# A change to a kernel

A Trainium2 kernel in raw Bass. Each change is traced through the code before it is run; then its result is given, and at the end why.

## The inputs

From the reference program:

~~~python
kernel_name = 'mk_adj_resnorm_d4_adj_r2_7f3ae9'
~~~

The reference program's inputs, by name, type and shape:

~~~text
x: float32 [8, 1500, 64]
adj: float32 [8, 1500, 1500]
L0_gnn_kernel: float32 [4, 64, 16]
L0_gnn_attention_kernel: float32 [4, 64, 16]
L0_gnn_attention_kernel_2: float32 [4, 64, 16]
L0_gnn_bias: float32 [1, 1, 4, 16]
L2_gnn_weight: float32 [64, 64]
L2_gnn_bias: float32 [64]
~~~

## The kernel

This version passes the check below.

~~~python
import concourse.bass as bass
from concourse import mybir
from contextlib import ExitStack
B, N, F = 8, 1500, 64
H, D = 4, 16
P = 125
NT = N // P
ST = 4
NS = NT // ST
C = ST * P
NG = B * NS
TPS = H * ST
TPG = NS * TPS
UPG = NS * H
RS, LS, NGS = 2, 3, 6
VW = 32
TERMS = [(0, 0), (0, 1), (0, 2), (1, 0), (1, 1), (2, 0)]
KS = len(TERMS) * D
BIG = 2.0 ** 30
FLOOR = -1.0e6
EPS = 1e-5
CONSTS = 14
LINKS = 5 + 4 * 5 + 3 * 2 + 3
STEPS = {2: [("divide",)], 3: [("residual",)], 4: [("centre",)], 5: [("variance",)], 6: [("scale", 0)], 8: [("low", 0)],
         14: [("centre",)], 15: [("variance",)], 17: [("scale", 1)], 19: [("low", 1)],
         25: [("centre",)], 26: [("variance",)], 29: [("scale", 2)], 31: [("low", 2)],
         41: [("centre",)], 42: [("variance",)], 45: [("scale", 3)]}
X_HIGH = [7, 18, 30]
DEGREES_AT = 37
def masked_by_pe(i):
    return False
def adj_resnorm(nc, x, adj, wv, wself, wother, bias0, w2, bias2, out):
    f32, bf16, f16, f8 = mybir.dt.float32, mybir.dt.bfloat16, mybir.dt.float16, mybir.dt.float8e4
    ALU, ACT, AX = mybir.AluOpType, mybir.ActivationFunctionType, mybir.AxisListType
    x_v = x.rearrange("b (s i k) f -> b i s k f", i=P, k=ST)
    out_v = out.rearrange("b (s i k) f -> b i s k f", i=P, k=ST)
    adj_v = adj.rearrange("b (s i k) m -> b s k i m", i=P, k=ST)
    ctx = ExitStack()
    with ctx:
        def sb(name, shape, dt):
            return ctx.enter_context(nc.sbuf_tensor(name, shape, dt))
        def sem(name):
            return ctx.enter_context(nc.semaphore(name))
        A = sb("A", [P, ST, N], bf16)
        A8 = sb("A8", [P, NT, N], f8)
        NEG = sb("NEG", [P, NGS, N], bf16)
        AT = sb("AT", [P, NS, N, ST], f8)
        FS = sb("FS", [KS, H, C], bf16)
        FO = sb("FO", [KS, H, N], bf16)
        R = sb("R", [P, RS, N], f32)
        L = sb("L", [P, LS, N], f32)
        PT = sb("PT", [P, 2, NT, C], f32)
        V = sb("V", [P, NT, H, D + 1], f32)
        VN = sb("VN", [P, NT, H, D], f32)
        XT = sb("XT", [F, C], f32)
        PARTS = sb("PARTS", [128, 3, N], bf16)
        REST = sb("REST", [128, C], f32)
        YT = sb("YT", [128, C], f32)
        O4 = sb("O4", [128, C], f32)
        OS = sb("OS", [P, NT, H, D + 1], f32)
        XIN = sb("XIN", [P, NT, F], f32)
        XR = sb("XR", [P, NT, F], f32)
        X = sb("X", [P, NT, F], f32)
        Y = sb("Y", [P, NT, F], f32)
        XP = sb("XP", [P, NT, 2 * F], f16)
        SQ = XP[:, :, :].rearrange("p t f -> p (t f)").bitcast(f32).rearrange("p (t f) -> p t f", f=F)
        DEG = sb("DEG", [P, NT], f32)
        RDEN = sb("RDEN", [P, NT], f32)
        RSUM = sb("RSUM", [P, NT, H], f32)
        MEAN = sb("MEAN", [P, NT], f32)
        RSTD = sb("RSTD", [P, NT], f32)
        CMAX = sb("CMAX", [P, 4, 3], f32)
        RMAX = sb("RMAX", [P, 4], f32)
        SHIFT = sb("SHIFT", [P, 4], f32)
        WV = sb("WV", [F, H, D], f32)
        WA = sb("WA", [F, 2, H, D], f32)
        WW = sb("WW", [128, 2, F], f32)
        B0 = sb("B0", [P, F], f32)
        B2 = sb("B2", [P, F], f32)
        ID = sb("ID", [128, 128], f32)
        IDB = sb("IDB", [128, 128], bf16)
        E4 = sb("E4", [128, D + 1], f32)
        NHALF = sb("NHALF", [P, NT], f32)
        SP_ = ctx.enter_context(nc.psum_tensor("SP_", [128, 3, 512], f32))
        TP = ctx.enter_context(nc.psum_tensor("TP", [128, 3, 512], f32))
        M0 = ctx.enter_context(nc.psum_tensor("M0", [128, 512], f32))
        M1 = ctx.enter_context(nc.psum_tensor("M1", [128, 512], f32))
        weights_in = sem("weights_in")
        const_ok = sem("const_ok")
        x_in = sem("x_in")
        xr_in = sem("xr_in")
        a_in = [sem(f"a_in{k}") for k in range(ST)]
        fs_in = [sem(f"fs_in{h}") for h in range(H)]
        fo_in = [sem(f"fo_in{h}") for h in range(H)]
        a8_ready = sem("a8_ready")
        neg_ready = sem("neg_ready")
        scores = sem("scores")
        relus = sem("relus")
        bank_free = sem("bank_free")
        rmax_ok = sem("rmax_ok")
        shift_ok = sem("shift_ok")
        l_ready = sem("l_ready")
        turned = sem("turned")
        exps = sem("exps")
        v_ready = sem("v_ready")
        pv_done = sem("pv_done")
        o4_ready = sem("o4_ready")
        ot_done = sem("ot_done")
        os_kept = sem("os_kept")
        m1_filled = sem("m1_filled")
        m1_read = sem("m1_read")
        hi_ready = sem("hi_ready")
        mid_ready = sem("mid_ready")
        lo_ready = sem("lo_ready")
        dve_seq = sem("dve_seq")
        deg_ok = sem("deg_ok")
        rden_ok = sem("rden_ok")
        var_ok = sem("var_ok")
        rstd_ok = sem("rstd_ok")
        x_ready = sem("x_ready")
        xh_ready = sem("xh_ready")
        xp_ready = sem("xp_ready")
        stored = sem("stored")
        stood = {e: sem(f"stood_{e}") for e in ("pe", "act", "dve", "pool")}
        block = ctx.enter_context(nc.Block())
        def three(ap):
            return ap.rearrange("p (a c) -> p a c", a=3)
        LAYER_AT = [(0 * TPS + 8, 0), (1 * TPS + 3, 1), (2 * TPS + 3, 2)]
        LATE = [(t - 7, ("AT", t)) for t in range(7, NT)]
        LAYERS = [(at + 2 * c + d, (kind, l, c)) for at, l in LAYER_AT for c in range(3) for d, kind in enumerate("YW")]
        NEXT = [(14, ("XT", 0)), (15, ("FE", 0)), (16, ("FT", 0)), (25, ("XT", 1)), (26, ("FE", 1)), (27, ("FT", 1)),
                (30, ("XT", 2)), (31, ("FE", 2)), (32, ("FT", 2))]
        EARLY = [(41 + t, ("AT", t)) for t in range(7)]
        FULL = sorted(LATE + LAYERS + NEXT + EARLY)
        FIRST = sorted(NEXT + EARLY)
        LAST = sorted(LATE + LAYERS)
        PRE = [("XT", 0), ("FE", 0), ("FT", 0), ("XT", 1), ("FE", 1), ("FT", 1), ("XT", 2), ("FE", 2), ("FT", 2)]
        assert len({at for at, _ in FULL}) == len(FULL) and FULL[-1][0] == TPG - 1
        def task_number(b, tasks, task):
            n = [x for _, x in tasks].index(task)
            if tasks is FIRST:
                return len(PRE) + n
            return (b - 1) * len(FULL) + (len(PRE) + len(FIRST) + n)
        def tasks_of(b, kind):
            return {"first": FIRST, "full": FULL, "last": LAST}[kind]
        NF = len(TERMS)
        @block.sync
        def _(sp):
            def load_parts(dst, sem_, side, h, cols):
                for n, pair in enumerate(TERMS):
                    sp.dma_start(dst[n * D:(n + 1) * D],
                                 PARTS[side * F + h * D:side * F + (h + 1) * D, pair[side], cols]).then_inc(sem_, 16)
            def load_x(dst, b, sem_):
                sp.dma_start(dst[:, :, :].rearrange("p (s k) f -> p s k f", k=ST), x_v[b]).then_inc(sem_, 16)
            def store(b):
                sp.wait_ge(x_ready, b * 4 + 4)
                sp.dma_start(out_v[b], X[:, :, :].rearrange("p (s k) f -> p s k f", k=ST)).then_inc(stored, 16)
            def graph(b, layers):
                for s in range(NS):
                    if s == 1:
                        if layers:
                            sp.wait_ge(dve_seq, (b - 1) * LINKS + 5)
                        load_x(XR, b, xr_in)
                    for h in range(H):
                        sp.wait_ge(scores, b * (3 * TPG) + 3 * (s * TPS + ST * h + ST))
                        if s == NS - 1:
                            if h == 0:
                                sp.wait_ge(lo_ready, b * 3 + 6)
                            load_parts(FO[:, h, :], fo_in[h], 1, h, slice(0, N))
                        sn = (s + 1) % NS
                        load_parts(FS[:, h, :], fs_in[h], 0, h, slice(sn * C, (sn + 1) * C))
                        if s == NS - 1 and h == 0:
                            load_x(XIN, (b + 2) % B, x_in)
                if layers:
                    store(b - 1)
            sp.sem_inc(stored, 16)
            load_x(XIN, 0, x_in)
            sp.dma_start(WV[:, :, :], wv.rearrange("h f o -> f h o")).then_inc(weights_in, 16)
            sp.dma_start(WA[:, 0, :, :], wself.rearrange("h f o -> f h o")).then_inc(weights_in, 16)
            sp.dma_start(WA[:, 1, :, :], wother.rearrange("h f o -> f h o")).then_inc(weights_in, 16)
            sp.dma_start(WW[0:F, 1, :], w2).then_inc(weights_in, 16)
            sp.dma_start(WW[F:2 * F, 1, :], w2).then_inc(weights_in, 16)
            sp.dma_start(B0[:, :], bias0.rearrange("a b h o -> (a b h o)").partition_broadcast(P)).then_inc(weights_in, 16)
            sp.dma_start(B2[:, :], bias2.partition_broadcast(P)).then_inc(weights_in, 16)
            sp.wait_ge(lo_ready, 3)
            for h in range(H):
                load_parts(FO[:, h, :], fo_in[h], 1, h, slice(0, N))
                load_parts(FS[:, h, :], fs_in[h], 0, h, slice(0, C))
            load_x(XIN, 1, x_in)
            graph(0, False)
            with sp.Fori(1, B) as b:
                graph(b, True)
            store(B - 1)
            for h in range(H):
                sp.wait_ge(fs_in[h], 16 * NF * (NG + 1))
                sp.wait_ge(fo_in[h], 16 * NF * (B + 1))
            sp.wait_ge(x_in, 16 * (B + 2))
            sp.wait_ge(xr_in, 16 * B)
            sp.wait_ge(stored, 16 * B + 16)
        @block.gpsimd
        def _(pool):
            made = [0]
            def const(ins):
                ins.then_inc(const_ok, 1)
                made[0] += 1
                pool.wait_ge(const_ok, made[0])
            for t in (ID, IDB, E4):
                const(nc.gpsimd.memset(t[:, :], 0.0))
            const(nc.gpsimd.memset(WW[:, 0, :], 0.0))
            const(nc.gpsimd.memset(NHALF[:, :], -0.5))
            const(nc.gpsimd.memset(V[:, :, :, D:D + 1], 1.0))
            def ones(ap, base, cols):
                const(nc.gpsimd.affine_select(out=ap, in_=ap, compare_op=ALU.not_equal, fill=1.0, base=-base,
                                              pattern=[[-1, cols]], channel_multiplier=1))
            ones(ID[:, :], 0, 128)
            ones(IDB[:, :], 0, 128)
            for c in range(4):
                ones(E4[:, :], VW * c, D + 1)
            for c in range(2):
                ones(WW[:, 0, :], F * c, F)
            assert made[0] == CONSTS
            def load(b, s, k):
                pool.dma_start(A[:, k, :], adj_v[b, s, k]).then_inc(a_in[k], 16)
            def negate(t, k):
                nc.gpsimd.tensor_scalar(NEG[:, t % NGS, :].rearrange("p (s k i) -> p s i k", k=ST, i=P),
                                        A[:, k, :].rearrange("p (s i k) -> p s i k", i=P, k=ST),
                                        -1.0, BIG, ALU.add, ALU.mult).then_inc(neg_ready, 1)
            def power(n):
                pool.wait_ge(var_ok, n + 1)
                nc.gpsimd.tensor_tensor(RSTD[:, :], RSTD[:, :], NHALF[:, :], ALU.pow).then_inc(rstd_ok, 1)
            def graph(b, layers):
                for s in range(NS):
                    g = b * NS + s
                    t0 = (s + 1) % NS * ST
                    for k in range(ST):
                        pool.wait_ge(a8_ready, g * ST + k + 1)
                        pool.wait_ge(neg_ready, g * ST + k + 1)
                        load(b if s + 1 < NS else (b + 1) % B, (s + 1) % NS, k)
                    if layers and s == 0:
                        power((b - 1) * 4)
                    for k in range(2):
                        pool.wait_ge(a_in[k], g * 16 + 32).then_inc(stood["pool"], 1)
                        negate(t0 + k, k)
                    if layers and s > 0:
                        power((b - 1) * 4 + s + 1)
                    for k in range(2, ST):
                        pool.wait_ge(a_in[k], g * 16 + 32)
                        pool.wait_ge(bank_free, b * (3 * TPG) + 3 * (s * TPS + TPS - ST + k - 2) + 3 + 3).then_inc(stood["pool"], 1)
                        negate(t0 + k, k)
                    if layers and s == 0:
                        power((b - 1) * 4 + 1)
            for k in range(ST):
                load(0, 0, k)
            for k in range(ST):
                pool.wait_ge(a_in[k], 16)
                negate(k, k)
            graph(0, False)
            with pool.Fori(1, B) as b:
                graph(b, True)
            for n in range(4):
                power((B - 1) * 4 + n)
            for k in range(ST):
                pool.wait_ge(a_in[k], 16 * (NG + 1))
        @block.tensor
        def _(pe):
            pe.wait_ge(weights_in, 7 * 16)
            pe.wait_ge(const_ok, CONSTS)
            def score(b, j):
                s, i = divmod(j % TPG, TPS)
                h, k = divmod(i, ST)
                g = b * NS + j // TPS
                if k == 0:
                    pe.wait_ge(fs_in[h], g * (16 * NF) + 16 * NF)
                    if s == 0:
                        pe.wait_ge(fo_in[h], b * (16 * NF) + 16 * NF * (j // TPG + 1))
                pe_mask = masked_by_pe(i)
                if pe_mask and h <= 1:
                    pe.wait_ge(neg_ready, g * ST + k + 1)
                for c in range(3):
                    pe.wait_ge(bank_free, b * (3 * TPG) + 3 * j + c + 1)
                    ins = nc.tensor.matmul(SP_[:P, c, 0:C], FS[:, h, k * P:(k + 1) * P], FO[:, h, c * C:(c + 1) * C],
                                           start=True, stop=not pe_mask)
                    if pe_mask:
                        ins = nc.tensor.matmul(SP_[:P, c, 0:C], IDB[:P, :P],
                                               NEG[:, (s * ST + k) % NGS, c * C:(c + 1) * C], start=False, stop=True)
                    ins.then_inc(scores, 1)
            def turn(b, j):
                pe.wait_ge(l_ready, b * TPG + j + 1 + RS)
                pe.wait_ge(exps, b * TPG + j + 1)
                for m in range(NT):
                    last = nc.tensor.transpose(TP[:P, m // 4, m % 4 * P:(m % 4 + 1) * P],
                                               L[:, j % LS, m * P:(m + 1) * P], ID[:P, :P])
                last.then_inc(turned, 1)
            def weigh(b, u):
                h = u % H
                pe.wait_ge(exps, b * TPG + ST * u + ST + 1)
                pe.wait_ge(os_kept, b * UPG + u + 1)
                if u == 0:
                    pe.wait_ge(v_ready, b + 1)
                for r in range(3):
                    for c in range(4):
                        last = nc.tensor.matmul(M0[VW * c:VW * c + D + 1, 0:C], V[:, 3 * c + r, h, :],
                                                PT[:, h % 2, 3 * c + r, :], start=(r == 0), stop=(r == 2))
                last.then_inc(pv_done, 1)
            def gather(b, u):
                pe.wait_ge(o4_ready, b * UPG + u + 1)
                for k in range(ST):
                    last = nc.tensor.matmul(M0[:P, k * VW:k * VW + D + 1], O4[:, k * P:(k + 1) * P], E4[:, :],
                                            start=True, stop=True)
                last.then_inc(ot_done, 1)
            def m1_task(b, n, task):
                if task[0] == "AT":
                    t = task[1]
                    pe.wait_ge(rden_ok, (b if t < 7 else b - 1) + 1)
                elif task[0] == "Y":
                    pe.wait_ge(xp_ready, (b - 1) * 3 + task[1] + 1)
                elif task[0] == "XT":
                    pe.wait_ge(x_in, b * 16 + 32)
                pe.wait_ge(m1_read, n + 1).then_inc(stood["pe"], 1)
                fill_m1(task).then_inc(m1_filled, 1)
            def fill_m1(task):
                kind, c = task[0], task[-1]
                if kind == "AT":
                    words = A8[:, c, :].bitcast(f32)
                    for q in range(NS):
                        last = nc.tensor.transpose(M1[:P, q * P:(q + 1) * P], words[:, q * P:(q + 1) * P], ID[:P, :P])
                elif kind == "Y":
                    for m in range(NT):
                        last = nc.tensor.matmul(M1[:, 0:C], XP[:, m, :], AT[:, m // ST, c * C:(c + 1) * C, m % ST],
                                                start=(m == 0), stop=(m == NT - 1))
                elif kind == "W":
                    for k in range(ST):
                        last = nc.tensor.matmul(M1[:P, k * F:(k + 1) * F], YT[:, k * P:(k + 1) * P],
                                                WW[:, 1 if task[1] == 1 else 0, :], start=True, stop=True)
                elif kind == "XT":
                    for k in range(ST):
                        last = nc.tensor.transpose(M1[:F, k * P:(k + 1) * P], XIN[:, ST * c + k, :], ID[:P, :P])
                elif kind == "FE":
                    for k in range(ST):
                        last = nc.tensor.matmul(M1[:P, k * F:(k + 1) * F], XT[:, k * P:(k + 1) * P],
                                                WV[:, :, :].rearrange("f h o -> f (h o)"), start=True, stop=True)
                else:
                    last = nc.tensor.matmul(M1[:, 0:C], WA[:, :, :, :].rearrange("f s h o -> f (s h o)"), XT[:, :],
                                            start=True, stop=True)
                return last
            pe.wait_ge(x_in, 16)
            for n, task in enumerate(PRE):
                pe.wait_ge(m1_read, n + 1)
                fill_m1(task).then_inc(m1_filled, 1)
            score(0, 0)
            score(0, 1)
            def graph(b, kind):
                tasks = tasks_of(b, kind)
                at = dict(tasks)
                for j in range(TPG):
                    if kind != "last":
                        score(b, j + 2)
                        turn(b, j)
                    if j % ST == 0 and (kind != "first" or j) and (kind != "last" or j == 0):
                        weigh(b, j // ST - 1) if j else weigh(b - 1, UPG - 1)
                    if j % ST == 1 and (kind != "first" or j > 1) and (kind != "last" or j == 1):
                        gather(b, j // ST - 1) if j > 1 else gather(b - 1, UPG - 1)
                    if j in at:
                        m1_task(b, task_number(b, tasks, at[j]), at[j])
            graph(0, "first")
            with pe.Fori(1, B) as b:
                graph(b, "full")
            graph(B, "last")
        @block.scalar
        def _(act):
            def relu(b, j):
                act.wait_ge(l_ready, b * TPG + j + 1)
                for c in range(3):
                    act.wait_ge(scores, b * (3 * TPG) + 3 * j + c + 1)
                    nc.scalar.activation(R[:, j % RS, c * C:(c + 1) * C], SP_[:P, c, 0:C], ACT.Relu,
                                         scale=4.0).then_inc(relus, 1)
            def expo(b, j):
                h, k = j // ST % H, j % ST
                act.wait_ge(turned, b * TPG + j + 1 + LS)
                nc.scalar.activation(PT[:, h % 2, :, k * P:(k + 1) * P].rearrange("p (a m) n -> p a m n", a=3),
                                     TP[:P, :, 0:C].rearrange("p a (m n) -> p a m n", m=4), ACT.Exp,
                                     scale=0.05).then_inc(exps, 1)
            def take(b, u):
                act.wait_ge(pv_done, b * UPG + u + 1)
                nc.scalar.activation(O4[:, :], M0[:, 0:C], ACT.Copy).then_inc(o4_ready, 1)
            def narrow(b, g, t):
                act.wait_ge(a_in[t % ST], g * 16 + 16).then_inc(stood["act"], 1)
                nc.scalar.activation(A8[:, t, :], A[:, t % ST, :], ACT.Copy, accum_out=DEG[:, t:t + 1],
                                     saturate=False).then_inc(a8_ready, 1)
            def values(b):
                nc.scalar.activation(V[:, :, :, 0:D], VN[:, :, :, :], ACT.Copy).then_inc(v_ready, 1)
            def read_m1(n, task):
                kind, c = task[0], task[-1]
                act.wait_ge(m1_filled, n + 1)
                if kind == "XT":
                    ins = nc.scalar.activation(XT[:, :], M1[:F, 0:C], ACT.Copy)
                elif kind == "FE":
                    ins = nc.scalar.activation(VN[:, ST * c:ST * (c + 1), :, :],
                                               M1[:P, 0:ST * F].rearrange("p (t h o) -> p t h o", h=H, o=D), ACT.Copy)
                else:
                    ins = nc.scalar.activation(YT[:, :], M1[:, 0:C], ACT.Copy)
                ins.then_inc(m1_read, 1)
            def high(n, c):
                act.wait_ge(m1_filled, n + 1)
                nc.scalar.activation(PARTS[:, 0, c * C:(c + 1) * C], M1[:, 0:C], ACT.Copy).then_inc(hi_ready, 1)
            def middle(n, c):
                act.wait_ge(m1_read, n + 2)
                nc.scalar.activation(PARTS[:, 1, c * C:(c + 1) * C], REST[:, :], ACT.Copy).then_inc(mid_ready, 1)
            def graph(b, kind):
                tasks = tasks_of(b, kind)
                at = dict(tasks)
                for j in range(TPG):
                    if kind != "last":
                        relu(b, j + 2)
                    if j % ST == 1 and (kind != "first" or j > 1) and (kind != "last" or j == 1):
                        take(b, j // ST - 1) if j > 1 else take(b - 1, UPG - 1)
                    task = at.get(j - 1)
                    if task and task[0] in ("XT", "FE", "Y"):
                        read_m1(task_number(b, tasks, task), task)
                    if task and task[0] == "FT":
                        if task[1] == NS - 1:
                            for h in (2, 3):
                                act.wait_ge(fs_in[h], b * (NS * 16 * NF) + NS * 16 * NF)
                        high(task_number(b, tasks, task), task[1])
                    task = at.get(j - 3)
                    if task and task[0] == "FT":
                        middle(task_number(b, tasks, task), task[1])
                    if j in X_HIGH and kind != "first":
                        act.wait_ge(x_ready, (b - 1) * 4 + X_HIGH.index(j) + 1)
                        nc.scalar.activation(XP[:, :, 0:F], X[:, :, :], ACT.Copy).then_inc(xh_ready, 1)
                    if kind != "last":
                        if j == 2:
                            act.wait_ge(m1_read, (len(PRE) if kind == "first" else task_number(b, tasks, LATE[0][1])) + 1)
                            values(b)
                        if j % TPS in (11, 12, 13, 14):
                            t = (j // TPS + 1) % NS * ST + j % TPS - 11
                            if j // TPS == NS - 1:
                                act.wait_ge(rden_ok, b + 1)
                                act.wait_ge(m1_filled, task_number(b, tasks, ("AT", t)) + 1)
                            narrow(b, b * NS + j // TPS + 1, t)
                        expo(b, j)
            for c in range(3):
                for d, kind in enumerate(("XT", "FE")):
                    read_m1(3 * c + d, (kind, c))
                high(3 * c + 2, c)
                middle(3 * c + 2, c)
            for t in range(ST):
                narrow(0, 0, t)
            relu(0, 0)
            relu(0, 1)
            graph(0, "first")
            with act.Fori(1, B) as b:
                graph(b, "full")
            graph(B, "last")
        @block.vector
        def _(dve):
            dve.sem_inc(bank_free, 3)
            dve.sem_inc(l_ready, RS)
            dve.sem_inc(turned, LS)
            dve.sem_inc(exps, 1)
            dve.sem_inc(m1_read, 1)
            nc.vector.memset(M0[:, :], 0.0).then_inc(os_kept, 1)
            dve.wait_ge(weights_in, 7 * 16)
            dve.wait_ge(const_ok, CONSTS)
            def mask(b, j, c):
                s, i = divmod(j % TPG, TPS)
                h, k = divmod(i, ST)
                if c == 0:
                    dve.wait_ge(turned, b * TPG + j + 1)
                    if h == 0:
                        dve.wait_ge(neg_ready, (b * NS + j // TPS) * ST + k + 1)
                dve.wait_ge(relus, b * (3 * TPG) + 3 * j + c + 1).then_inc(stood["dve"], 1)
                if masked_by_pe(i):
                    in1 = R[:, j % RS, c * C:(c + 1) * C]
                else:
                    in1 = NEG[:, (s * ST + k) % NGS, c * C:(c + 1) * C]
                nc.vector.tensor_tensor_reduce(out=L[:, j % LS, c * C:(c + 1) * C], in0=SP_[:P, c, 0:C],
                                               in1=in1, scale=1.0, scalar=FLOOR, op0=ALU.add, op1=ALU.max,
                                               accum_out=CMAX[:, j % 4, c:c + 1]).then_inc(bank_free, 1)
            def row_max(b, j):
                dve.wait_ge(bank_free, b * (3 * TPG) + 3 * j + 3 + 3)
                nc.vector.tensor_reduce(RMAX[:, j % 4:j % 4 + 1], CMAX[:, j % 4, :], AX.X, ALU.max).then_inc(rmax_ok, 1)
            def shift(b, j):
                dve.wait_ge(rmax_ok, b * TPG + j + 1)
                m = RMAX[:, j % 4:j % 4 + 1]
                if masked_by_pe(j % TPS):
                    nc.vector.tensor_copy(SHIFT[:, j % 4:j % 4 + 1], m).then_inc(shift_ok, 1)
                else:
                    nc.vector.scalar_tensor_tensor(out=SHIFT[:, j % 4:j % 4 + 1], in0=m, scalar=5.0, in1=m,
                                                   op0=ALU.mult, op1=ALU.max).then_inc(shift_ok, 1)
            def leaky(b, j):
                dve.wait_ge(shift_ok, b * TPG + j + 1)
                row, m = L[:, j % LS, :], SHIFT[:, j % 4:j % 4 + 1]
                if masked_by_pe(j % TPS):
                    nc.vector.tensor_scalar(row, row, m, None, ALU.subtract).then_inc(l_ready, 1)
                else:
                    nc.vector.scalar_tensor_tensor(out=row, in0=row, scalar=m, in1=R[:, j % RS, :],
                                                   op0=ALU.subtract, op1=ALU.add).then_inc(l_ready, 1)
            def keep(b, u):
                s, h = divmod(u, H)
                dve.wait_ge(ot_done, b * UPG + u + 1)
                nc.vector.tensor_copy(OS[:, s * ST:(s + 1) * ST, h, :],
                                      M0[:P, 0:ST * VW].rearrange("p (k o) -> p k o", k=ST)[:, :, 0:D + 1]).then_inc(os_kept, 1)
            def keep_adj(n, t):
                dve.wait_ge(m1_filled, n + 1)
                words = AT[:, :, :, :].rearrange("p q n k -> p (q n k)").bitcast(f32).rearrange("p (q n) -> p q n", q=NS)
                nc.vector.tensor_copy(words[:, :, t * P:(t + 1) * P],
                                      M1[:P, 0:NS * P].rearrange("p (q n) -> p q n", q=NS)).then_inc(m1_read, 1)
            def rest(hi, c):
                if not isinstance(hi, int) or hi > 1:
                    dve.wait_ge(lo_ready, hi - 1)
                dve.wait_ge(hi_ready, hi)
                nc.vector.tensor_tensor(REST[:, :], M1[:, 0:C], PARTS[:, 0, c * C:(c + 1) * C],
                                        ALU.subtract).then_inc(m1_read, 1)
            def low(mid, c):
                dve.wait_ge(mid_ready, mid)
                nc.vector.tensor_tensor(PARTS[:, 2, c * C:(c + 1) * C], REST[:, :], PARTS[:, 1, c * C:(c + 1) * C],
                                        ALU.subtract).then_inc(lo_ready, 1)
            bc3 = [P, NT, F]
            y3, x3 = Y[:, :, :], X[:, :, :]
            def degrees(b):
                dve.wait_ge(a8_ready, b * NT + NT)
                nc.vector.tensor_scalar(DEG[:, :], DEG[:, :], 1.0, None, ALU.add).then_inc(deg_ok, 1)
                dve.wait_ge(deg_ok, b + 1)
                nc.vector.reciprocal(RDEN[:, :], DEG[:, :]).then_inc(rden_ok, 1)
            class Layers:
                def __init__(self, b):
                    self.base, self.b, self.n = (b - 1) * LINKS, b - 1, 0
                def link(self, make):
                    if self.n:
                        dve.wait_ge(dve_seq, self.base + self.n).then_inc(stood["dve"], 1)
                    make().then_inc(dve_seq, 1)
                    self.n += 1
                def divide(self):
                    dve.wait_ge(os_kept, self.b * UPG + UPG + 1)
                    self.link(lambda: nc.vector.tensor_scalar(RSUM[:, :, :], OS[:, :, :, D], 1e-30, None, ALU.max))
                    self.link(lambda: nc.vector.reciprocal(RSUM[:, :, :], RSUM[:, :, :]))
                    self.link(lambda: nc.vector.tensor_tensor(
                        y3.rearrange("p t (h o) -> p (t h) o", h=H), OS[:, :, :, 0:D].rearrange("p t h o -> p (t h) o"),
                        RSUM[:, :, :].rearrange("p t h -> p (t h)").unsqueeze(2).to_broadcast([P, NT * H, D]), ALU.mult))
                def residual(self):
                    self.link(lambda: nc.vector.tensor_tensor(y3, y3, B0[:, :].unsqueeze(1).to_broadcast(bc3), ALU.add))
                    dve.wait_ge(xr_in, self.b * 16 + 16)
                    self.link(lambda: nc.vector.scalar_tensor_tensor(out=y3, in0=y3, scalar=0.0, in1=XR[:, :, :],
                                                                     op0=ALU.max, op1=ALU.add))
                def centre(self):
                    self.link(lambda: nc.vector.tensor_reduce(MEAN[:, :], y3, AX.X, ALU.add))
                    self.link(lambda: nc.vector.tensor_scalar(MEAN[:, :], MEAN[:, :], 1.0 / F, None, ALU.mult))
                    self.link(lambda: nc.vector.tensor_tensor(y3, y3, MEAN[:, :].unsqueeze(2).to_broadcast(bc3), ALU.subtract))
                def variance(self):
                    self.link(lambda: nc.vector.tensor_tensor(SQ, y3, y3, ALU.mult))
                    self.link(lambda: nc.vector.tensor_reduce(RSTD[:, :], SQ, AX.X, ALU.add))
                    dve.wait_ge(dve_seq, self.base + self.n).then_inc(stood["dve"], 1)
                    nc.vector.tensor_scalar(RSTD[:, :], RSTD[:, :], 1.0 / F, EPS, ALU.mult, ALU.add).then_inc(var_ok, 1)
                def scale(self, l):
                    dve.wait_ge(rstd_ok, self.b * 4 + l + 1)
                    if l == 0:
                        dve.wait_ge(stored, self.b * 16 + 16)
                    nc.vector.tensor_tensor(x3, y3, RSTD[:, :].unsqueeze(2).to_broadcast(bc3), ALU.mult).then_inc(x_ready, 1)
                def x_low(self, l):
                    dve.wait_ge(xh_ready, self.b * 3 + l + 1)
                    nc.vector.tensor_tensor(XP[:, :, F:2 * F], x3, XP[:, :, 0:F], ALU.subtract).then_inc(xp_ready, 1)
                def add_up(self, n, l, c):
                    dve.wait_ge(m1_filled, n + 1).then_inc(stood["dve"], 1)
                    ps = M1[:P, 0:ST * F].rearrange("p (t f) -> p t f", f=F)
                    y, xx = Y[:, ST * c:ST * (c + 1), :], X[:, ST * c:ST * (c + 1), :]
                    if l < 2:
                        ins = nc.vector.tensor_tensor(y, ps, xx, ALU.add)
                    else:
                        ins = nc.vector.scalar_tensor_tensor(out=y, in0=ps, scalar=0.5, in1=xx, op0=ALU.is_gt, op1=ALU.add)
                    ins.then_inc(m1_read, 1)
                    dve.wait_ge(m1_read, n + 2).then_inc(stood["dve"], 1)
                    cols = [P, ST, F]
                    if l == 0 and c == 0:
                        dve.wait_ge(rden_ok, self.b + 1).then_inc(stood["dve"], 1)
                    if l == 0:
                        r = RDEN[:, ST * c:ST * (c + 1)].unsqueeze(2).to_broadcast(cols)
                        self.link(lambda: nc.vector.tensor_tensor(y, y, r, ALU.mult))
                        self.link(lambda: nc.vector.tensor_tensor(y, y, xx, ALU.add))
                    if l == 1:
                        self.link(lambda: nc.vector.tensor_tensor(y, y, B2[:, :].unsqueeze(1).to_broadcast(cols), ALU.add))
            def graph(b, kind):
                tasks = tasks_of(b, kind)
                at = dict(tasks)
                lay = Layers(b) if kind != "first" else None
                for j in range(TPG):
                    if kind != "last":
                        mask(b, j + 1, 0)
                        row_max(b, j)
                        mask(b, j + 1, 1)
                        shift(b, j)
                    if j % ST == 2 and (kind != "first" or j > 2) and (kind != "last" or j == 2):
                        keep(b, j // ST - 1) if j > 2 else keep(b - 1, UPG - 1)
                    task = at.get(j - 1)
                    if j == 0 and kind == "full":
                        n = (b - 1) * len(FULL) + (len(PRE) + len(FIRST)) - 1
                        keep_adj(n, 6)
                    elif j == 0 and kind == "last":
                        keep_adj((b - 1) * len(FULL) + (len(PRE) + len(FIRST)) - 1, 6)
                    if task and task[0] == "AT":
                        keep_adj(task_number(b, tasks, task), task[1])
                    if task and task[0] == "W":
                        lay.add_up(task_number(b, tasks, task), task[1], task[2])
                    task = at.get(j - 2)
                    if task and task[0] == "FT":
                        rest(b * 3 + 3 + task[1] + 1, task[1])
                    task = at.get(j - 4)
                    if task and task[0] == "FT":
                        low(b * 3 + 3 + task[1] + 1, task[1])
                    if lay:
                        for step in STEPS.get(j, ()):
                            STEP_OF[step[0]](lay, *step[1:])
                    if kind != "last":
                        if j == DEGREES_AT:
                            degrees(b)
                        mask(b, j + 1, 2)
                        leaky(b, j)
                if lay:
                    assert lay.n == LINKS, lay.n
            STEP_OF = {"divide": Layers.divide, "residual": Layers.residual, "centre": Layers.centre,
                            "variance": Layers.variance, "scale": Layers.scale, "low": Layers.x_low}
            for c in range(3):
                rest(c + 1, c)
                low(c + 1, c)
            for c in range(3):
                mask(0, 0, c)
            graph(0, "first")
            with dve.Fori(1, B) as b:
                graph(b, "full")
            graph(B, "last")
_INS = ['x', 'adj', 'L0_gnn_kernel', 'L0_gnn_attention_kernel', 'L0_gnn_attention_kernel_2', 'L0_gnn_bias',
        'L2_gnn_weight', 'L2_gnn_bias']
def kernel(**inputs):
    import numpy as _np
    import concourse.bacc as _bacc
    from concourse import mybir as _mybir
    from concourse.bass_utils import run_bass_kernel_spmd as _run
    nc = _bacc.Bacc("TRN2", target_bir_lowering=False, num_devices=1)
    arrays, args = {}, []
    for name in _INS:
        a = _np.ascontiguousarray(inputs[name])
        arrays[f"in_{name}_dram"] = a
        args.append(nc.dram_tensor(f"in_{name}_dram", a.shape, _mybir.dt.from_np(a.dtype), kind="ExternalInput").ap())
    out = nc.dram_tensor("out_0_dram", (B, N, F), _mybir.dt.float32, kind="ExternalOutput").ap()
    adj_resnorm(nc, *args, out)
    r = _run(nc, [arrays], core_ids=[0])
    return r.results[0]["out_0_dram"]
~~~

## The check

Each version is built for the chip and then run in the instruction-level simulator with its race detector on. The run must end, and the outputs must be finite and agree with the reference within bounds. A version can fail by a data race, a semaphore race, a deadlock, NaN or inf, wrong values, a read of memory that it has not written, or a refusal by the build. The simulator fills memory that was never written with NaN and refuses most reads of bytes that still belong to an earlier tile.

## Change 1, to the kernel above

~~~diff
--- before.py
+++ after.py
@@ -12,7 +12,7 @@
 TPS = H * ST
 TPG = NS * TPS
 UPG = NS * H
-RS, LS, NGS = 2, 3, 6
+RS, LS, NGS = 3, 3, 6
 VW = 32
 TERMS = [(0, 0), (0, 1), (0, 2), (1, 0), (1, 1), (2, 0)]
 KS = len(TERMS) * D
@@ -21,12 +21,14 @@
 EPS = 1e-5
 CONSTS = 14
 LINKS = 5 + 4 * 5 + 3 * 2 + 3
-STEPS = {2: [("divide",)], 3: [("residual",)], 4: [("centre",)], 5: [("variance",)], 6: [("scale", 0)], 8: [("low", 0)],
-         14: [("centre",)], 15: [("variance",)], 17: [("scale", 1)], 19: [("low", 1)],
-         25: [("centre",)], 26: [("variance",)], 29: [("scale", 2)], 31: [("low", 2)],
-         41: [("centre",)], 42: [("variance",)], 45: [("scale", 3)]}
-X_HIGH = [7, 18, 30]
+STEPS = {3: [("divide",)], 4: [("residual",)], 5: [("centre",)], 6: [("variance",)], 8: [("scale", 0)], 10: [("low", 0)],
+         16: [("centre",)], 17: [("variance",)], 19: [("scale", 1)], 21: [("low", 1)],
+         28: [("centre",)], 29: [("variance",)], 31: [("scale", 2)], 33: [("low", 2)],
+         42: [("centre",)], 43: [("variance",)], 45: [("scale", 3)]}
+X_HIGH = [9, 20, 32]
 DEGREES_AT = 37
+AT0, ATN = 42, 6
+NARROW_AT = [11, 27, 44]
 def masked_by_pe(i):
     return False
 def adj_resnorm(nc, x, adj, wv, wself, wother, bias0, w2, bias2, out):
@@ -59,7 +61,6 @@
         O4 = sb("O4", [128, C], f32)
         OS = sb("OS", [P, NT, H, D + 1], f32)
         XIN = sb("XIN", [P, NT, F], f32)
-        XR = sb("XR", [P, NT, F], f32)
         X = sb("X", [P, NT, F], f32)
         Y = sb("Y", [P, NT, F], f32)
         XP = sb("XP", [P, NT, 2 * F], f16)
@@ -88,7 +89,6 @@
         weights_in = sem("weights_in")
         const_ok = sem("const_ok")
         x_in = sem("x_in")
-        xr_in = sem("xr_in")
         a_in = [sem(f"a_in{k}") for k in range(ST)]
         fs_in = [sem(f"fs_in{h}") for h in range(H)]
         fo_in = [sem(f"fo_in{h}") for h in range(H)]
@@ -125,12 +125,12 @@
         block = ctx.enter_context(nc.Block())
         def three(ap):
             return ap.rearrange("p (a c) -> p a c", a=3)
-        LAYER_AT = [(0 * TPS + 8, 0), (1 * TPS + 3, 1), (2 * TPS + 3, 2)]
-        LATE = [(t - 7, ("AT", t)) for t in range(7, NT)]
+        LAYER_AT = [(10, 0), (22, 1), (36, 2)]
+        LATE = [(t - ATN, ("AT", t)) for t in range(ATN, NT)]
         LAYERS = [(at + 2 * c + d, (kind, l, c)) for at, l in LAYER_AT for c in range(3) for d, kind in enumerate("YW")]
-        NEXT = [(14, ("XT", 0)), (15, ("FE", 0)), (16, ("FT", 0)), (25, ("XT", 1)), (26, ("FE", 1)), (27, ("FT", 1)),
-                (30, ("XT", 2)), (31, ("FE", 2)), (32, ("FT", 2))]
-        EARLY = [(41 + t, ("AT", t)) for t in range(7)]
+        NEXT = [(16, ("XT", 0)), (17, ("FE", 0)), (18, ("FT", 0)), (28, ("XT", 1)), (29, ("FE", 1)), (30, ("FT", 1)),
+                (32, ("XT", 2)), (33, ("FE", 2)), (34, ("FT", 2))]
+        EARLY = [(AT0 + t, ("AT", t)) for t in range(ATN)]
         FULL = sorted(LATE + LAYERS + NEXT + EARLY)
         FIRST = sorted(NEXT + EARLY)
         LAST = sorted(LATE + LAYERS)
@@ -157,10 +157,6 @@
                 sp.dma_start(out_v[b], X[:, :, :].rearrange("p (s k) f -> p s k f", k=ST)).then_inc(stored, 16)
             def graph(b, layers):
                 for s in range(NS):
-                    if s == 1:
-                        if layers:
-                            sp.wait_ge(dve_seq, (b - 1) * LINKS + 5)
-                        load_x(XR, b, xr_in)
                     for h in range(H):
                         sp.wait_ge(scores, b * (3 * TPG) + 3 * (s * TPS + ST * h + ST))
                         if s == NS - 1:
@@ -170,7 +166,10 @@
                         sn = (s + 1) % NS
                         load_parts(FS[:, h, :], fs_in[h], 0, h, slice(sn * C, (sn + 1) * C))
                         if s == NS - 1 and h == 0:
-                            load_x(XIN, (b + 2) % B, x_in)
+                            load_x(XIN, b, x_in)
+                        if layers and s == 0 and h == 0:
+                            sp.wait_ge(dve_seq, (b - 1) * LINKS + 5)
+                            load_x(XIN, (b + 1) % B, x_in)
                 if layers:
                     store(b - 1)
             sp.sem_inc(stored, 16)
@@ -194,8 +193,7 @@
             for h in range(H):
                 sp.wait_ge(fs_in[h], 16 * NF * (NG + 1))
                 sp.wait_ge(fo_in[h], 16 * NF * (B + 1))
-            sp.wait_ge(x_in, 16 * (B + 2))
-            sp.wait_ge(xr_in, 16 * B)
+            sp.wait_ge(x_in, 16 * (2 * B + 1))
             sp.wait_ge(stored, 16 * B + 16)
         @block.gpsimd
         def _(pool):
@@ -239,6 +237,8 @@
                     if layers and s == 0:
                         power((b - 1) * 4)
                     for k in range(2):
+                        if layers or s > 0:
+                            pool.wait_ge(bank_free, b * (3 * TPG) + 3 * (s * TPS - ST + k + 2) + 3 + 3)
                         pool.wait_ge(a_in[k], g * 16 + 32).then_inc(stood["pool"], 1)
                         negate(t0 + k, k)
                     if layers and s > 0:
@@ -265,32 +265,33 @@
         def _(pe):
             pe.wait_ge(weights_in, 7 * 16)
             pe.wait_ge(const_ok, CONSTS)
-            def score(b, j):
+            def score(b, j, c):
                 s, i = divmod(j % TPG, TPS)
                 h, k = divmod(i, ST)
                 g = b * NS + j // TPS
-                if k == 0:
+                if k == 0 and c == 0:
                     pe.wait_ge(fs_in[h], g * (16 * NF) + 16 * NF)
                     if s == 0:
                         pe.wait_ge(fo_in[h], b * (16 * NF) + 16 * NF * (j // TPG + 1))
                 pe_mask = masked_by_pe(i)
-                if pe_mask and h <= 1:
+                if c == 0 and pe_mask and h <= 1:
                     pe.wait_ge(neg_ready, g * ST + k + 1)
-                for c in range(3):
-                    pe.wait_ge(bank_free, b * (3 * TPG) + 3 * j + c + 1)
-                    ins = nc.tensor.matmul(SP_[:P, c, 0:C], FS[:, h, k * P:(k + 1) * P], FO[:, h, c * C:(c + 1) * C],
-                                           start=True, stop=not pe_mask)
-                    if pe_mask:
-                        ins = nc.tensor.matmul(SP_[:P, c, 0:C], IDB[:P, :P],
-                                               NEG[:, (s * ST + k) % NGS, c * C:(c + 1) * C], start=False, stop=True)
-                    ins.then_inc(scores, 1)
-            def turn(b, j):
-                pe.wait_ge(l_ready, b * TPG + j + 1 + RS)
-                pe.wait_ge(exps, b * TPG + j + 1)
-                for m in range(NT):
+                pe.wait_ge(bank_free, b * (3 * TPG) + 3 * j + c + 1)
+                ins = nc.tensor.matmul(SP_[:P, c, 0:C], FS[:, h, k * P:(k + 1) * P], FO[:, h, c * C:(c + 1) * C],
+                                       start=True, stop=not pe_mask)
+                if pe_mask:
+                    ins = nc.tensor.matmul(SP_[:P, c, 0:C], IDB[:P, :P],
+                                           NEG[:, (s * ST + k) % NGS, c * C:(c + 1) * C], start=False, stop=True)
+                ins.then_inc(scores, 1)
+            def turn(b, j, half):
+                if half == 0:
+                    pe.wait_ge(l_ready, b * TPG + j + 1 + RS)
+                    pe.wait_ge(exps, b * TPG + j + 1)
+                for m in range(half * NT // 2, (half + 1) * NT // 2):
                     last = nc.tensor.transpose(TP[:P, m // 4, m % 4 * P:(m % 4 + 1) * P],
                                                L[:, j % LS, m * P:(m + 1) * P], ID[:P, :P])
-                last.then_inc(turned, 1)
+                if half == 1:
+                    last.then_inc(turned, 1)
             def weigh(b, u):
                 h = u % H
                 pe.wait_ge(exps, b * TPG + ST * u + ST + 1)
@@ -311,11 +312,11 @@
             def m1_task(b, n, task):
                 if task[0] == "AT":
                     t = task[1]
-                    pe.wait_ge(rden_ok, (b if t < 7 else b - 1) + 1)
+                    pe.wait_ge(rden_ok, (b if t < ATN else b - 1) + 1)
                 elif task[0] == "Y":
                     pe.wait_ge(xp_ready, (b - 1) * 3 + task[1] + 1)
                 elif task[0] == "XT":
-                    pe.wait_ge(x_in, b * 16 + 32)
+                    pe.wait_ge(x_in, b * 32 + 32)
                 pe.wait_ge(m1_read, n + 1).then_inc(stood["pe"], 1)
                 fill_m1(task).then_inc(m1_filled, 1)
             def fill_m1(task):
@@ -347,19 +348,24 @@
             for n, task in enumerate(PRE):
                 pe.wait_ge(m1_read, n + 1)
                 fill_m1(task).then_inc(m1_filled, 1)
-            score(0, 0)
-            score(0, 1)
+            for j in range(2):
+                for c in range(3):
+                    score(0, j, c)
             def graph(b, kind):
                 tasks = tasks_of(b, kind)
                 at = dict(tasks)
                 for j in range(TPG):
-                    if kind != "last":
-                        score(b, j + 2)
-                        turn(b, j)
-                    if j % ST == 0 and (kind != "first" or j) and (kind != "last" or j == 0):
-                        weigh(b, j // ST - 1) if j else weigh(b - 1, UPG - 1)
+                    back = (b, j - 1) if j else (b - 1, TPG - 1)
+                    turns = (kind != "first" or j) and (kind != "last" or j == 0)
+                    for c in range(3):
+                        if kind != "last":
+                            score(b, j + 2, c)
+                        if turns and c < 2:
+                            turn(*back, c)
                     if j % ST == 1 and (kind != "first" or j > 1) and (kind != "last" or j == 1):
-                        gather(b, j // ST - 1) if j > 1 else gather(b - 1, UPG - 1)
+                        weigh(b, j // ST - 1) if j > 1 else weigh(b - 1, UPG - 1)
+                    if j % ST == 2 and (kind != "first" or j > 2) and (kind != "last" or j == 2):
+                        gather(b, j // ST - 1) if j > 2 else gather(b - 1, UPG - 1)
                     if j in at:
                         m1_task(b, task_number(b, tasks, at[j]), at[j])
             graph(0, "first")
@@ -368,12 +374,12 @@
             graph(B, "last")
         @block.scalar
         def _(act):
-            def relu(b, j):
-                act.wait_ge(l_ready, b * TPG + j + 1)
-                for c in range(3):
-                    act.wait_ge(scores, b * (3 * TPG) + 3 * j + c + 1)
-                    nc.scalar.activation(R[:, j % RS, c * C:(c + 1) * C], SP_[:P, c, 0:C], ACT.Relu,
-                                         scale=4.0).then_inc(relus, 1)
+            def relu(b, j, c):
+                if c == 0:
+                    act.wait_ge(l_ready, b * TPG + j + 1)
+                act.wait_ge(scores, b * (3 * TPG) + 3 * j + c + 1)
+                nc.scalar.activation(R[:, j % RS, c * C:(c + 1) * C], SP_[:P, c, 0:C], ACT.Relu,
+                                     scale=4.0).then_inc(relus, 1)
             def expo(b, j):
                 h, k = j // ST % H, j % ST
                 act.wait_ge(turned, b * TPG + j + 1 + LS)
@@ -411,9 +417,10 @@
                 at = dict(tasks)
                 for j in range(TPG):
                     if kind != "last":
-                        relu(b, j + 2)
-                    if j % ST == 1 and (kind != "first" or j > 1) and (kind != "last" or j == 1):
-                        take(b, j // ST - 1) if j > 1 else take(b - 1, UPG - 1)
+                        relu(b, j + 2, 0)
+                        relu(b, j + 2, 1)
+                    if j % ST == 2 and (kind != "first" or j > 2) and (kind != "last" or j == 2):
+                        take(b, j // ST - 1) if j > 2 else take(b - 1, UPG - 1)
                     task = at.get(j - 1)
                     if task and task[0] in ("XT", "FE", "Y"):
                         read_m1(task_number(b, tasks, task), task)
@@ -432,13 +439,15 @@
                         if j == 2:
                             act.wait_ge(m1_read, (len(PRE) if kind == "first" else task_number(b, tasks, LATE[0][1])) + 1)
                             values(b)
-                        if j % TPS in (11, 12, 13, 14):
-                            t = (j // TPS + 1) % NS * ST + j % TPS - 11
+                        if 0 <= j - NARROW_AT[j // TPS] < ST:
+                            t = (j // TPS + 1) % NS * ST + j - NARROW_AT[j // TPS]
                             if j // TPS == NS - 1:
                                 act.wait_ge(rden_ok, b + 1)
                                 act.wait_ge(m1_filled, task_number(b, tasks, ("AT", t)) + 1)
                             narrow(b, b * NS + j // TPS + 1, t)
-                        expo(b, j)
+                        relu(b, j + 2, 2)
+                    if (kind != "first" or j) and (kind != "last" or j == 0):
+                        expo(b, j - 1) if j else expo(b - 1, TPG - 1)
             for c in range(3):
                 for d, kind in enumerate(("XT", "FE")):
                     read_m1(3 * c + d, (kind, c))
@@ -446,8 +455,9 @@
                 middle(3 * c + 2, c)
             for t in range(ST):
                 narrow(0, 0, t)
-            relu(0, 0)
-            relu(0, 1)
+            for j in range(2):
+                for c in range(3):
+                    relu(0, j, c)
             graph(0, "first")
             with act.Fori(1, B) as b:
                 graph(b, "full")
@@ -540,8 +550,8 @@
                         RSUM[:, :, :].rearrange("p t h -> p (t h)").unsqueeze(2).to_broadcast([P, NT * H, D]), ALU.mult))
                 def residual(self):
                     self.link(lambda: nc.vector.tensor_tensor(y3, y3, B0[:, :].unsqueeze(1).to_broadcast(bc3), ALU.add))
-                    dve.wait_ge(xr_in, self.b * 16 + 16)
-                    self.link(lambda: nc.vector.scalar_tensor_tensor(out=y3, in0=y3, scalar=0.0, in1=XR[:, :, :],
+                    dve.wait_ge(x_in, self.b * 32 + 48)
+                    self.link(lambda: nc.vector.scalar_tensor_tensor(out=y3, in0=y3, scalar=0.0, in1=XIN[:, :, :],
                                                                      op0=ALU.max, op1=ALU.add))
                 def centre(self):
                     self.link(lambda: nc.vector.tensor_reduce(MEAN[:, :], y3, AX.X, ALU.add))
@@ -589,14 +599,15 @@
                         row_max(b, j)
                         mask(b, j + 1, 1)
                         shift(b, j)
-                    if j % ST == 2 and (kind != "first" or j > 2) and (kind != "last" or j == 2):
-                        keep(b, j // ST - 1) if j > 2 else keep(b - 1, UPG - 1)
+                        mask(b, j + 1, 2)
+                    if j % ST == 3 and (kind != "first" or j > 3) and (kind != "last" or j == 3):
+                        keep(b, j // ST - 1) if j > 3 else keep(b - 1, UPG - 1)
                     task = at.get(j - 1)
                     if j == 0 and kind == "full":
                         n = (b - 1) * len(FULL) + (len(PRE) + len(FIRST)) - 1
-                        keep_adj(n, 6)
+                        keep_adj(n, ATN - 1)
                     elif j == 0 and kind == "last":
-                        keep_adj((b - 1) * len(FULL) + (len(PRE) + len(FIRST)) - 1, 6)
+                        keep_adj((b - 1) * len(FULL) + (len(PRE) + len(FIRST)) - 1, ATN - 1)
                     if task and task[0] == "AT":
                         keep_adj(task_number(b, tasks, task), task[1])
                     if task and task[0] == "W":
@@ -613,7 +624,6 @@
                     if kind != "last":
                         if j == DEGREES_AT:
                             degrees(b)
-                        mask(b, j + 1, 2)
                         leaky(b, j)
                 if lay:
                     assert lay.n == LINKS, lay.n
~~~

### Trace

1. Hunks in diff order.
   - RS goes 2 to 3: R grows, and the l_ready preload becomes 3.
   - STEPS, X_HIGH, AT0, ATN and NARROW_AT retime layers, transposes and narrowing.
   - XR and xr_in go. XIN carries the residual, with two loads per graph on x_in.
   - LAYER_AT, LATE, NEXT and EARLY move the M1 tasks.
   - Pool gains a bank_free wait before `negate` for k = 0, 1.
   - PE: `score` goes per bank; `turn` runs in halves one trip later; weigh and gather move one trip later.
   - ACT: relu is split, expo goes one trip later, take moves to j%4==2, narrow moves.
   - DVE: `mask(b, j + 1, 2)` goes before keep, keep moves to j%4==3, residual reads XIN.

2. Space, bytes per partition. A 12000, A8, NEG, AT, R and L 18000 each, FS 4000, FO 12000, PT 48000: 166000. V, VN, XT: 174336. PARTS, REST, YT, O4: 189336. OS, XIN, X, Y, XP: 204888. Small tensors about 464, constants 2676: 208028. The Trainium skill's SBUF page gives 224 KiB less 16 KiB of scratch, about 208 KiB. It fits, with about 4,800 to spare for padding.

3. M1 schedule. LATE 0..5, layers 10..15, 22..27 and 36..41, NEXT 16-18, 28-30 and 32-34, EARLY 42..47. All are distinct and the last is 47, so the assertion holds. FULL has 39 entries. Only AT5 at trip 47 crosses the boundary, and `keep_adj(n, ATN - 1)` keeps it at j = 0.

4. XIN counts. Start: x[0] at 16, x[1] at 32. Graph 0's XT waits `b * 32 + 32` = 32 and reads x[1]. At s = 2 x[0] is loaded: 48. Graph 1's residual waits `self.b * 32 + 48` = 48. Then `dve_seq >= (b-1)*LINKS+5` precedes the load of x[2]: 64, which XT of graph 1 awaits. s = 2 loads x[1]: 80; graph 2's residual waits 80. After graph 7: 272 = 16*17, equal to both the last residual's wait and SP's final wait.

5. Can an XIN load overwrite a live read? The s = 2 load follows `lo_ready >= b*3+6`, met only after low of FT2, hence after every XT transpose. The s = 0 load follows link 5, the second residual instruction (divide makes 3 links), which had itself waited for the previous load. No two XIN DMAs are in flight together, so x_in is never filled by two.

6. Does SP's dve_seq wait stall anything needed for link 5? Divide at DVE trip 3 needs keep(b-1,11), issued earlier in trip 3. SP still owes FS for h = 1..3 of s = 1, needed first at score 20. Residual runs at trip 4, so no cycle.

7. R ring. relu(j+2) waits l_ready >= j+3; with preload 3 that is leaky(j-1), the last reader of slot (j+2)%3. 48%3 = 0 keeps slots consistent across graphs. `turn` waits j+1+RS, which is leaky(j).

8. Cycle over the main loop at trip j. PE score(j+2,c) needs mask(j+1,c), DVE trip j. That needs relu(j+1,c), ACT trip j-1, and turn(j-2), PE trip j-1. turn(j-1) between the scores needs leaky(j-1), DVE trip j-1, and expo(j-2), ACT trip j-1. expo(j-2) needs turn(j-2), PE trip j-1. relu(j+1,2) there needs score(j+1,2), the same PE trip. Each dependence points back or to an earlier place in the same trip. First graph: turn and expo skip j = 0; last graph: `turns` and expo run only at j = 0 for tile 47.

9. TP halves: m = 0..5 and 6..11. The first half waits for expo of the preceding tile and only the second signals turned, so expo never reads TP while it is filled. PE matmuls complete in program order by the Trainium skill's TensorE page, so one increment covers both halves.

10. Weigh(u) at PE 4u+5 needs expo(4u+3), ACT 4u+4. Take at ACT 4u+6, gather at PE 4u+6, keep at DVE 4u+7, next weigh at 4u+9 with its os_kept wait. PT[h%2] is rewritten by expo(4u+8) at ACT 4u+9, after take's pv_done. `values(b)` at ACT trip 2 follows take(b-1,11) in that trip, so V is not overwritten under weigh.

11. NEG ring of 6. s = 0, k = 0: tile 4 takes slot 4, last tile 10 of the previous graph, last masked at j = -2, that is 46; the new wait names `s*TPS - ST + k + 2` = -2. s = 1, k = 0: slot 2, tile 2, last j = 14, named 14. s = 2, k = 0: slot 0, tile 6, last 30, named 30. For k = 2 the old wait names 12, 28, 44. Graph 0, s = 0 skips a wait for unused slots.

12. Could Pool's order deadlock? power 0 needs variance at DVE 6, scale 0 at 8. power 1 needs trip 17, scale at 19; tiles 4..7 are negated before it. power 2 needs 29 and precedes tiles 10, 11, wanted at DVE 33. power 3 needs 43, scale at 45; tile 2 of the next graph is wanted at DVE trip 1. Clear.

13. Layers. Low at 10, 21, 33 precedes Y at 10, 22, 36 through xp_ready; X_HIGH 9, 20, 32 each follow scale by a trip. W ends at 15, 27, 41, so add_up ends at 16, 28, 42, before centre in the same trips. SQ aliases XP, and each variance comes after W's m1_filled, hence after the Y reads.

14. A8 and DEG. Narrow at 44..47 waits rden_ok and AT t's m1_filled, PE 42..45. Narrow at 11 overwrites tile 4, whose transpose was at PE 46; ACT has just waited m1_filled for Y at 10. Tiles 8..11 at 27..30 follow AT at 2..5. Degrees at 37 needs a8_ready 12, reached at ACT 30.

15. PARTS. FT0 at PE 18 follows scores to 20, so all s = 0 FO and FS loads have landed. FT1 at 30 follows score 32, covering FS h = 3 at 28. FT2 at 34 follows score 36, covering h = 0, 1; ACT waits for h = 2, 3. REST is guarded by lo_ready; rest at 20, 32, 36 and low at 22, 34, 38 interleave properly.

16. Nothing found. The riskiest new access is the residual's read of the shared XIN, closed by `dve.wait_ge(x_in, self.b * 32 + 48)` and SP's dve_seq and lo_ready waits. The forecast is a pass, the remaining risk being an ordering the race detector cannot follow.

Verdict before the run: it passes the check (chance of passing: 84 in 100).

### Result

The version passed the check.

## Why change 1 passed

A near version failed with a data race:

~~~text
RaceCondition: Single-core race (core 0)
WRITE(NEG) without proper synchronization with prior op READ(NEG) which is DVE instruction #148, but this WRITE is only synchronized with DVE instructions through #146.
Prior Instruction I-6191 : DVE TENSOR_TENSOR_REDUCE_ADD_MAX out=[dt.float32@L_set+1000:[[4500, 125], [1, 500]], dt.float32@CMAX_set+11:[[12, 125], [1, 1]]] in=[dt.float32@SP__set+1024:[[1536, 125], [1, 500]], dt.bfloat16@NEG_set+5500:[[9000, 125], [1, 500]], -1000000, 1] isa_opcode=174 verify=True op_name=TENSOR_TENSOR_REDUCE_ADD_MAX rd1_en=True subdim=0 shape=CustomDveShape.TTSS imm2=0.0 row=1 perf_max=0 stateful=False 
[cut]
~~~

From that version to this one:

~~~diff
--- before.py
+++ after.py
@@ -238,4 +238,6 @@
                         power((b - 1) * 4)
                     for k in range(2):
+                        if layers or s > 0:
+                            pool.wait_ge(bank_free, b * (3 * TPG) + 3 * (s * TPS - ST + k + 2) + 3 + 3)
                         pool.wait_ge(a_in[k], g * 16 + 32).then_inc(stood["pool"], 1)
                         negate(t0 + k, k)
~~~

The tight place is the six-slot NEG ring. The near message prints `NEG_set+5500` (slot 3, columns from 1000), `CMAX_set+11` (`j % 4` = 3, c = 2) and `L_set+1000` (slot 0). These fit `mask` of tile 15, c = 2, the last read of NEG tile 3. The writer is not printed; likely it is `negate` of tile 9, at s = 1, k = 1.

Without the added lines, in graph 0, where Pool runs no `power`, Pool's latest link to DVE there is the `a8_ready` wait for narrow of tile 7 at ACT trip 14. Before it, of the banks of score tile 16, ACT has run only `relu(b, j + 2, 0)` and `relu(b, j + 2, 1)`; score (16, 1) needs `mask` (15, 1). In the new DVE order `shift` and then `mask(b, j + 1, 2)` follow, which fits "#146" against "#148".

The earlier kernel was protected twice. Its `relu` took all three banks before narrow. With RS = 2 its `l_ready` wait for tile 16 covered `leaky` of tile 14, issued after `mask` (15, 2). RS = 3 reaches only `leaky` of tile 13.

The added wait names 16 - 4 + 1 + 2 = 15 and asks for 3*15 + 6 = 51: the preload of 3 plus 48 completed masks. At s = 2, k = 1 it names 31, for tile 7. The rule, from the message, is that a write must be synchronised with earlier reads of the same bytes.

The trace in hindsight. The forecast was right. Step 11 decided it: its ring slots and last readers recount correctly, and the added wait names exactly those. For the added wait it worked only k = 0 by hand, where `mask` (14, 2) and (30, 2) are already covered by the ACT chain. The near run points to k = 1, NEG tile 3 read by `mask` (15, 2) at DVE trip 14, which the step did not write out. Step 16 ranked XIN as riskiest; the only recorded failure lies in NEG.

The space sum of 208028, the x_in total of 272 and the 39 tasks all recount. The pass settles, for the simulator, the doubts over space padding, the trip-shifted cycle and XIN sharing; a run on the chip is not run.

To carry over. When a ring such as R is deepened and a stage such as `relu` is split around another producer, recheck which waits on other rings, here NEG, relied on the old depth and order. Work every index of the added wait's loop, not only the first.
